# A change to a kernel

A Trainium2 kernel in raw Bass for eight cores. Each change is traced through the code before it is run; then its result is given, and at the end why.

## The inputs

From the reference program:

~~~python
kernel_name = 'mk_recurrent_d1_jaxref_1024_9d6f33'
def setup_inputs(seed: int = 0):
    np.random.seed(seed)
    _w = jnp.asarray
    def _L0_attn_setup():
        import jax, jax.numpy as jnp
        import numpy as np
        D_MODEL = 1024
        N_HEADS = 16
        D_K = D_MODEL // N_HEADS
        THETA = 10000.0
        EPS = 1e-08
        def _apply_rope(t):
            s = t.shape[-2]
            pos = jnp.arange(s, dtype=jnp.float32)
            kidx = jnp.arange(D_K // 2, dtype=jnp.float32)
            ang = pos[:, None] / THETA ** (2.0 * kidx / D_K)
            cos, sin = (jnp.cos(ang), jnp.sin(ang))
            x1 = t[..., 0::2]
            x2 = t[..., 1::2]
            r1 = cos * x1 - sin * x2
            r2 = sin * x1 + cos * x2
            return jnp.stack([r1, r2], axis=-1).reshape(t.shape)
        def _my_softmax(x, axis):
            m = jnp.max(x, axis=axis, keepdims=True)
            e = jnp.exp(x - m)
            return e / (jnp.sum(e, axis=axis, keepdims=True) + EPS)
        key = jax.random.key(seed)
        ks = jax.random.split(key, 9)
        B, S = (4, 2048)
        x = jax.random.normal(ks[0], (B, S, D_MODEL), dtype=jnp.float32)
        scale = 0.02
        Wq = jax.random.normal(ks[1], (D_MODEL, D_MODEL), dtype=jnp.float32) * scale
        Wk = jax.random.normal(ks[2], (D_MODEL, D_MODEL), dtype=jnp.float32) * scale
        Wv = jax.random.normal(ks[3], (D_MODEL, D_MODEL), dtype=jnp.float32) * scale
        Wo = jax.random.normal(ks[4], (D_MODEL, D_MODEL), dtype=jnp.float32) * scale
        bq = jax.random.normal(ks[5], (D_MODEL,), dtype=jnp.float32) * scale
        bk = jax.random.normal(ks[6], (D_MODEL,), dtype=jnp.float32) * scale
        bv = jax.random.normal(ks[7], (D_MODEL,), dtype=jnp.float32) * scale
        bo = jax.random.normal(ks[8], (D_MODEL,), dtype=jnp.float32) * scale
        return {'x': x, 'Wq': Wq, 'bq': bq, 'Wk': Wk, 'bk': bk, 'Wv': Wv, 'bv': bv, 'Wo': Wo, 'bo': bo}
    _L0_attn_in = _L0_attn_setup()
    def _L0_ffn_setup():
        import jax, jax.numpy as jnp
        import numpy as np
        DIM = 1024
        HIDDEN = 3072
        SCALE = 1.0 / 127.0
        def _dequant(w_int, dtype):
            return w_int.astype(dtype) * jnp.asarray(SCALE, dtype)
        key = jax.random.key(seed)
        k_x, k_g, k_u, k_d = jax.random.split(key, 4)
        x = jax.random.normal(k_x, (4, 2048, DIM), dtype=jnp.float32)
        w_gate = jax.random.randint(k_g, (HIDDEN, DIM), -127, 128, dtype=jnp.int32)
        w_up = jax.random.randint(k_u, (HIDDEN, DIM), -127, 128, dtype=jnp.int32)
        w_down = jax.random.randint(k_d, (DIM, HIDDEN), -127, 128, dtype=jnp.int32)
        return {'x': x, 'w_gate': w_gate, 'w_up': w_up, 'w_down': w_down}
    _L0_ffn_in = _L0_ffn_setup()
    _d = {
        "L0_attn_x": _L0_attn_in["x"],
        "L0_attn_Wq": _L0_attn_in["Wq"],
        "L0_attn_bq": _L0_attn_in["bq"],
        "L0_attn_Wk": _L0_attn_in["Wk"],
        "L0_attn_bk": _L0_attn_in["bk"],
        "L0_attn_Wv": _L0_attn_in["Wv"],
        "L0_attn_bv": _L0_attn_in["bv"],
        "L0_attn_Wo": _L0_attn_in["Wo"],
        "L0_attn_bo": _L0_attn_in["bo"],
        "L0_ffn_w_gate": _L0_ffn_in["w_gate"],
        "L0_ffn_w_up": _L0_ffn_in["w_up"],
        "L0_ffn_w_down": _L0_ffn_in["w_down"],
    }
    _x0 = _d["L0_attn_x"]
    _d["L0_attn_x"] = jax.random.normal(jax.random.fold_in(jax.random.key(seed), 1), (8, 4096, 1024), dtype=_x0.dtype)
    del _x0
    return _d
~~~

## The kernel

This version passes the check below. Parts that the changes do not touch are left out, as marked.

~~~python
import contextlib
import numpy as np
import ml_dtypes
import concourse.bass as bass
import concourse.mybir as mybir
from concourse.bass_utils import run_bass_kernel_spmd
F32 = mybir.dt.float32
BF16 = mybir.dt.bfloat16
I32 = mybir.dt.int32
AF = mybir.ActivationFunctionType
ALU = mybir.AluOpType
D = 1024
NH = 16
DK = 64
NG = 8
HID = 3072
# ... lines 17 to 29 stand in the diff
        self.steps = [(g, it, i) for g in range(NG) for it in range(nIT) for i in range(4 * it + 3)]
        self.n = len(self.steps)
        self.first = {}
# ... lines 33 to 72 stand in the diff
                due.append(self.first[2 * g, tt] - 5)
                early.append(self.first[2 * g - 1, 0] + 6 if g > 0 else -99)
            elif kind == "T":
# ... lines 76 to 81 left out
        for k in reversed(range(len(due))):
            run = min(run, due[k])
# ... lines 84 to 138 stand in the diff
    nJT = S // 128
    plan = Plan(nIT)
    NSTEP = plan.n
    NGRP = NG * nIT
# ... lines 143 to 152 stand in the diff
    wk_l = nc.dram_tensor("wk_l", [NG, 128, D], F32, kind="ExternalInput").ap()
    wv_l = nc.dram_tensor("wv_l", [NG // 2, 128, 2 * D], F32, kind="ExternalInput").ap()
    wo_l = nc.dram_tensor("wo_l", [128, NDC * D], F32, kind="ExternalInput").ap()
    bq_l = nc.dram_tensor("bq_l", [128, NG], F32, kind="ExternalInput").ap()
    bk_l = nc.dram_tensor("bk_l", [128, NG], F32, kind="ExternalInput").ap()
    bo_l = nc.dram_tensor("bo_l", [128, NDC], F32, kind="ExternalInput").ap()
    bv_l = nc.dram_tensor("bv_l", [1, D], F32, kind="ExternalInput").ap()
    ctab_d = nc.dram_tensor("ctab", [128, S], BF16, kind="ExternalInput").ap()
    stab_d = nc.dram_tensor("stab", [128, S], BF16, kind="ExternalInput").ap()
    tri_d = nc.dram_tensor("tri", [128, 256], BF16, kind="ExternalInput").ap()
    id_d = nc.dram_tensor("ident", [128, 128], BF16, kind="ExternalInput").ap()
# ... lines 164 to 168 left out
    with stack:
        sb = lambda name, shape, dt: stack.enter_context(nc.sbuf_tensor(name, shape, dt)).ap()
        sem = lambda name: stack.enter_context(nc.semaphore(name))
        xnT = sb("xnT", [128, NDC * S], BF16)
# ... lines 173 to 181 stand in the diff
        bvb = sb("bvb", [128, D], F32)
        tri = sb("tri_s", [128, 256], BF16)
        idn = sb("id_s", [128, 128], BF16)
        bqs = sb("bqs", [128, NG], F32)
        bks = sb("bks", [128, NG], F32)
        bos = sb("bos", [128, NDC], F32)
# ... lines 188 to 192 left out
        rden = sb("rden", [128, 16], F32)
        epsv = sb("epsv", [128, 1], F32)
        ctab, stab = tabs[:, 0:S], tabs[:, S:2 * S]
# ... lines 196 to 207 stand in the diff
        UA, UB, TD, RB = [nrm[:, i * 1024:(i + 1) * 1024].bitcast(F32) for i in range(4)]
        cb = [cbs[:, i * 512:(i + 1) * 512] for i in range(2)]
        NW = 9
        W = [lnx[:, i * 1024:(i + 1) * 1024] for i in range(NW)]
# ... lines 212 to 219 left out
        CC = stack.enter_context(nc.psum_tensor("CC", [128, 1024], F32)).ap()
        FF = stack.enter_context(nc.psum_tensor("FF", [128, 1024], F32)).ap()
        Sl = [SS[:, i * 1024:(i + 1) * 1024] for i in range(2)]
        C = [CC[:, i * 512:(i + 1) * 512] for i in range(2)]
        F = [FF[:, i * 512:(i + 1) * 512] for i in range(2)]
# ... lines 225 to 240 stand in the diff
        s_conv = sem("s_conv")
        s_wo = sem("s_wo")
        s_w = [sem(f"s_w{i}") for i in range(NW)]
        s_wdone, s_o = sem("s_wdone"), sem("s_o")
        s_sg, s_h, s_g2, s_prod = sem("s_sg"), sem("s_h"), sem("s_g2"), sem("s_prod")
        s_tp, s_add = sem("s_tp"), sem("s_add")
        s_ct = [sem("s_ct0"), sem("s_ct1")]
        s_xr = [sem(f"s_xr{i}") for i in range(6)]
        s_st = [sem(f"s_st{i}") for i in range(6)]
        xnT4 = xnT.rearrange("p (a r c) -> p a r c", a=NDC, r=nRT, c=128)
        xnT3 = xnT.rearrange("p (a s) -> p a s", a=NDC, s=S)
        V4 = [v.rearrange("p (t b c) -> p t b c", t=nJT, b=3, c=64) for v in Vs]
        tri3 = tri.rearrange("p (h c) -> p h c", h=2, c=128)
        P3 = [p.rearrange("p (h c) -> p h c", h=2, c=512) for p in P]
# ... lines 255 to 262 stand in the diff
            @block.gpsimd
            def _(pool):
                pool.dma_start(out=wq_s[0], in_=wq_l[0]).then_inc(s_wq[0], 16)
                pool.dma_start(out=wk_s[0], in_=wk_l[0]).then_inc(s_wk[0], 16)
                pool.memset(epsv, 1e-5).then_inc(s_one, 1)
                pool.dma_start(out=wv_s, in_=wv_l[0]).then_inc(s_wv, 16)
                pool.memset(V4[0][:, :, 1, :], 1.0).then_inc(s_one, 1)
                pool.memset(V4[1][:, :, 1, :], 1.0).then_inc(s_one, 1)
                pool.dma_start(out=wq_s[1], in_=wq_l[1]).then_inc(s_wq[1], 16)
                pool.dma_start(out=wk_s[1], in_=wk_l[1]).then_inc(s_wk[1], 16)
                pool.wait_ge(s_xnb, nRT)
                pool.memset(V4[2][:, :, 1, :], 1.0).then_inc(s_one, 1)
# ... lines 275 to 286 stand in the diff
                pool.dma_start(out=wo_s, in_=wo_l).then_inc(s_wo, 16)
                def load_context(t):
# ... lines 289 to 297 stand in the diff
                def load_x(rt):
                    if rt >= 6:
# ... lines 300 to 306 stand in the diff
                    if t + 1 < nIT:
                        load_context(t + 1)
# ... lines 309 to 316 left out
                for i in range(6):
                    pool.wait_ge(s_st[i], 16 * len(range(i, nRT, 6)))
            @block.sync
            def _(sp):
                def load_x(rt):
                    if rt >= 6:
                        sp.wait_ge(s_xnb, rt - 5)
                    sp.dma_start(out=xl[rt % 6], in_=xin[rt * 128:(rt + 1) * 128, :]).then_inc(s_x[rt % 6], 16)
                def load_weight(n):
# ... lines 326 to 334 stand in the diff
                sp.dma_start(out=stab, in_=stab_d).then_inc(s_tab, 16)
                load_x(4)
# ... lines 337 to 405 stand in the diff
                        g, it, i = plan.steps[s + 1]
                        if s + 1 >= 2:
                            pe.wait_ge(s_exp, s)
                        if i == 0:
                            pe.wait_ge(s_rope, plan.rope_at["Q", g, it] + 1)
                        if i == 4 * it:
                            pe.wait_ge(s_rope, plan.rope_at["K", g, it] + 1)
                        tiles = key_tiles(it, i)
                        q = Qs[plan.group_index(g, it) % 10]
                        for k, (j, w, r, off) in enumerate(tiles):
                            for h in range(2):
                                mm = pe.matmul(Sl[(s + 1) % 2][:, h * 512 + off:h * 512 + off + w],
                                               Ks[g % 2][64 * h:64 * h + 64, j * 128:(j + 1) * 128],
                                               q[64 * h:64 * h + 64, r:r + w],
                                               start=True, stop=True, skip_group_check=True,
                                               tile_position=(64 * h, 0))
                                if k == len(tiles) - 1:
# ... lines 423 to 456 stand in the diff
                        t, k = divmod(n - 6, 64)
                        if k < 48 and k % 2 == 0:
# ... lines 459 to 461 left out
                        elif k % 2 == 0:
                            pe.wait_ge(s_prod, NDC * t + (k - 48) // 2 + 1)
                        else:
                            pe.wait_ge(s_g2, NDC * t + (k - 48) // 2 + 1)
                    return bank[n % 6]
                def output_transposes(rt):
                    pe.wait_ge(s_prod, NDC * (rt // 4 + 1))
# ... lines 469 to 476 left out
                for t in range(nIT):
                    for hc in range(NHC):
                        for part in range(2):
# ... lines 480 to 482 left out
                            for d in range(NDC):
                                mm = pe.matmul(b, W[n % NW][:, d * 128:(d + 1) * 128],
# ... lines 485 to 489 left out
                    for oc in range(NDC):
# ... lines 491 to 500 left out
                        for j in range(3):
# ... lines 502 to 505 left out
                            for k in range(8):
                                mm = pe.matmul(b, W[n % NW][:, k * 128:(k + 1) * 128],
                                               hid[:, (8 * j + k) * 512:(8 * j + k + 1) * 512],
                                               start=(j == 0 and k == 0), stop=(j == 2 and k == 7),
                                               skip_group_check=True)
# ... lines 511 to 514 left out
            def _(act):
# ... lines 516 to 519 left out
                for s in SLOTS:
                    for rt in rt_at.get(s + 4, []):
                        q = rt % 4
                        act.wait_ge(s_aggr, rt + 1)
                        act.activation(lnlg[:, q:q + 1], lnag[:, 2 * q + 1:2 * q + 2], AF.Ln,
                                       bias=epsv).then_inc(s_lnl, 1)
                        act.wait_ge(s_lnl, rt + 1)
                        act.activation(lnsc[:, q:q + 1], lnlg[:, q:q + 1], AF.Exp, scale=-0.5).then_inc(s_rstd, 1)
# ... lines 528 to 547 stand in the diff
                        n = NHC * t + hc
                        act.wait_ge(s_wdone, NWT * t + 2 * hc + 1)
# ... lines 550 to 556 stand in the diff
                        n = NDC * t + oc
                        act.wait_ge(s_wdone, NWT * t + 2 * NHC + 3 * oc + 3)
                        if n >= 4:
                            act.wait_ge(s_prod, n - 3)
                        else:
                            act.wait_ge(s_rope, NROPE)
# ... lines 563 to 565 left out
            def _(dve):
                rt_at = {}
                for rt, s in plan.t_slot.items():
# ... lines 569 to 575 stand in the diff
                        m = dve.tensor_mul(p[:, :, 384:512], p[:, :, 384:512], tri3)
                    m.then_inc(s_mask, 1)
                def context_evict(G):
# ... lines 579 to 585 stand in the diff
                    dve.transpose(TD[0:64, :], UA[64:128, :]).then_inc(s_den, 1)
                    dve.transpose(TD[64:128, :], UB[0:64, :]).then_inc(s_den, 1)
                    dve.wait_ge(s_den, 2 * G + 2)
                    dve.reciprocal(rden, TD3[:, :, 0]).then_inc(s_rec, 1)
                    dve.wait_ge(s_rec, G + 1)
                    dve.transpose(RB3, rden.unsqueeze(2).broadcast_to([128, 16, 32])).then_inc(s_rb, 1)
                    dve.wait_ge(s_rb, G + 1)
                    if G >= 2:
                        dve.wait_ge(s_cst[G % 2], 16 * (G // 2))
# ... lines 595 to 625 stand in the diff
                            og, ot = divmod(G - 10, nIT)
                            dve.wait_ge(s_qk, 2 * (plan.first[og, ot] + 4 * ot + 3))
                    else:
# ... lines 629 to 641 stand in the diff
                    dve.wait_ge(s_x[rt % 6], 16 * (rt // 6 + 1))
# ... lines 643 to 646 left out
                def ln_shift(rt):
                    q = rt % 4
# ... lines 649 to 679 stand in the diff
                        dve.wait_ge(s_sg, n + 1)
# ... lines 681 to 685 left out
                    for oc in range(NDC):
# ... lines 687 to 690 left out
                        dve.scalar_tensor_tensor(prod[:, oc * 512:(oc + 1) * 512],
                                                 bank[(64 * t + 48 + 2 * oc) % 6], bos[:, oc:oc + 1], gdn[n % 4],
                                                 ALU.add, ALU.mult).then_inc(s_prod, 1)
# ... lines 694 to 696 left out
def _perm():
# ... lines 698 to 704 stand in the diff
    wq = np.ascontiguousarray(np.asarray(Wq, dtype=np.float32)[pi])
    wk = np.ascontiguousarray(np.asarray(Wk, dtype=np.float32)[pi])
# ... lines 707 to 725 left out
    pos = np.arange(S, dtype=np.float32)
    kidx = np.arange(32, dtype=np.float32)
# ... lines 728 to 735 stand in the diff
    d["tri"] = np.ascontiguousarray(np.concatenate([tri, tri], 1)).astype(ml_dtypes.bfloat16)
    d["ident"] = np.eye(128, dtype=np.float32).astype(ml_dtypes.bfloat16)
    return d
def kernel(L0_attn_x, L0_attn_Wq, L0_attn_bq, L0_attn_Wk, L0_attn_bk, L0_attn_Wv,
# ... lines 740 to 742 left out
    Bn, S, _ = x.shape
# ... lines 744 to 750 left out
~~~

## The check

Each version is built for the chip and then run in the instruction-level simulator with its race detector on. The run must end, and the outputs must be finite and agree with the reference within bounds. A version can fail by a data race, a semaphore race, a deadlock, NaN or inf, wrong values, a read of memory that it has not written, or a refusal by the build. The simulator fills memory that was never written with NaN and refuses most reads of bytes that still belong to an earlier tile. The race detector takes semaphore waits and drains, with what follows from them, as order. Queue order serves between TensorE's matmuls and transposes, except in the row-tile case below; on another engine it does not order a compute instruction's write after an earlier compute instruction's read, whatever the distance. It also counts as data races, when nothing orders them, two engines on one PSUM bank and 32-partition quadrant, reads included; two matmuls from different row tiles of one tiling mode into one bank and quadrant; and two Pool instructions in which different Q7 cores both read or both write the same 16 partitions, the cores being counted from each operand's start partition. A wait on an engine's compute instruction covers its earlier compute instructions. Most reads of SBUF or PSUM bytes last written under another tensor's name are refused, padding included.

## Change 1, to the kernel above

~~~diff
--- before.py
+++ after.py
@@ -17,13 +17,18 @@
 NHC = HID // 128
 NDC = D // 128
 NWT = 2 * NHC + 3 * NDC
-FULL_NS = 1024
+SWAP = [(i + 16) % 32 for i in range(32)]
 def key_tiles(it, i):
     if i < 4 * it:
         return [(i, 512, 0, 0)]
     return {0: [(4 * it, 512, 0, 0)],
             1: [(4 * it + 1, 384, 128, 0), (4 * it + 3, 128, 384, 384)],
             2: [(4 * it + 2, 256, 256, 0)]}[i - 4 * it]
+def context_blocks(it):
+    if it == 0:
+        return [(5, [0, 1, 2])]
+    return ([(5, [0, 1, 2, 3])] + [(i + 3, [i, i + 1]) for i in range(4, 4 * it, 2)]
+            + [(4 * it + 4, [4 * it, 4 * it + 1, 4 * it + 2])])
 class Plan:
     def __init__(self, nIT):
         self.nIT = nIT
@@ -33,40 +38,46 @@
         for s, (g, it, i) in enumerate(self.steps):
             if i == 0:
                 self.first[g, it] = s
-        self.pv = {}
-        for s, (g, it, i) in enumerate(self.steps):
-            lag = i + (2 if i >= 4 * it else 1)
-            slot = self.first[g, it] + max(lag, 4 + i // 2)
-            self.pv.setdefault(slot, []).append(s)
-        self.last_slot = max(self.pv)
-        self.pv_slot = {s: slot for slot, l in self.pv.items() for s in l}
+        self.halves, self.half_at, self.freed, self.group_end, self.end_slot = [], {}, {}, {}, {}
+        for g in range(NG):
+            for it in range(nIT):
+                blocks = context_blocks(it)
+                b = self.first[g, it]
+                for n, (slot, steps) in enumerate(blocks):
+                    for second in range(2):
+                        self.half_at.setdefault(b + slot + second, []).append(len(self.halves))
+                        self.halves.append(([b + i for i in steps], second, n == 0, n == len(blocks) - 1))
+                    for i in steps:
+                        self.freed[b + i] = len(self.halves)
+                self.group_end[self.group_index(g, it)] = len(self.halves)
+                self.end_slot.setdefault(b + slot + 1, []).append(self.group_index(g, it))
+        self.last_slot = max(self.half_at)
         self.first_slot = -16
         self._order(nIT)
         self._place(nIT)
     def group_index(self, g, it):
         return g * self.nIT + it
     def _order(self, nIT):
-        f = [("T", 0, 0, r) for r in range(4)]
-        f += [("Q", 0, 0, 0), ("T", 0, 1, 0), ("K", 0, 0, 0), ("T", 0, 1, 1),
-              ("V", 0, 0, 0), ("T", 0, 1, 2), ("V", 0, 0, 1), ("T", 0, 1, 3),
-              ("Q", 0, 1, 0), ("K", 0, 1, 0), ("V", 0, 1, 0), ("V", 0, 1, 1)]
+        f = [("T", 0, 0, 0), ("T", 0, 0, 1),
+             ("P", 0, 0, 0), ("T", 0, 1, 0), ("V", 0, 0, 0), ("T", 0, 1, 1), ("V", 0, 0, 1),
+             ("P", 0, 1, 0), ("V", 0, 1, 0), ("V", 0, 1, 1)]
         for tt in range(2, nIT):
-            f += [("T", 0, tt, r) for r in range(4)]
-            f += [("Q", 0, tt, 0), ("K", 0, tt, 0), ("V", 0, tt, 0), ("V", 0, tt, 1)]
+            f += [("T", 0, tt, 0), ("T", 0, tt, 1),
+                  ("P", 0, tt, 0), ("V", 0, tt, 0), ("V", 0, tt, 1)]
         for g in range(1, NG):
             for tt in range(nIT):
-                f += [("Q", g, tt, 0), ("K", g, tt, 0)]
+                f += [("P", g, tt, 0)]
                 if g % 2 == 0:
                     f += [("V", g // 2, tt, 0), ("V", g // 2, tt, 1)]
         self.fill = f
         self.at = {k: n for n, k in enumerate(f)}
         self.rope_at = {}
         for n, (kind, g, tt, _) in enumerate(f):
-            if kind in "QK":
-                self.rope_at[kind, g, tt] = len(self.rope_at)
+            if kind == "P":
+                self.rope_at["Q", g, tt] = len(self.rope_at)
+                self.rope_at["K", g, tt] = len(self.rope_at)
     def _place(self, nIT):
-        cost = {"T": 8 * 64, "Q": 8 * 216, "K": 8 * 216, "V": 16 * 108}
-        units = {"T": 8, "Q": 8, "K": 8, "V": 16}
+        cost = {"T": 16 * 64, "P": 16 * 216, "V": 16 * 108}
         due, early = [], []
         for kind, g, tt, part in self.fill:
             if kind == "V":
@@ -84,55 +95,54 @@
             due[k] = run
         self.fill_units, self.fill_done, self.t_slot = {}, {}, {}
         n = 0
-        for s in (-11, -10, -9, -8, -7, -6, -5, -4, -3, -2, -1):
-            take = 1 if s < -7 else 2 if s < -3 else 1
-            for _ in range(take):
-                if s == -11:
-                    break
-                self._put(n, s, units)
-                n += 1
+        for s in (-10, -9, -8, -7, -6, -5, -4, -3):
+            self._put(n, s)
+            n += 1
         pe = {}
         for s, (g, it, i) in enumerate(self.steps):
             ns = sum(w for _, w, _, _ in key_tiles(it, i)) * 216 // 512
             pe[s - 1] = pe.get(s - 1, 0) + ns
-            pe[self.pv_slot[s]] = pe.get(self.pv_slot[s], 0) + 2 * ns
+        for slot, ks in self.half_at.items():
+            for k in ks:
+                for p in self.halves[k][0]:
+                    _, it, i = self.steps[p]
+                    pe[slot] = pe.get(slot, 0) + sum(w for _, w, _, _ in key_tiles(it, i)) * 216 // 512
         done_units = 0
         acc = 0.0
+        ended = -9
         for s in range(0, self.n):
             level, need, base, t = 0.0, 0.0, 0.0, s
             for k in range(n, len(self.fill)):
-                part = units[self.fill[k][0]]
-                need += cost[self.fill[k][0]] * ((part - done_units) / part if k == n else 1.0)
+                need += cost[self.fill[k][0]] * ((16 - done_units) / 16 if k == n else 1.0)
                 while t <= max(due[k], s):
                     base += pe.get(t, 0)
                     t += 1
                 level = max(level, (need + base) / (t - s))
             acc += level - pe.get(s, 0)
-            tok = 0
-            while n < len(self.fill) and acc > 0 and early[n] <= s:
-                kind = self.fill[n][0]
-                if kind == "T" and tok:
-                    break
-                acc -= cost[kind] / units[kind]
+            while n < len(self.fill) and acc > 0 and early[n] <= s and ended < s - 1:
+                acc -= cost[self.fill[n][0]] / 16
                 done_units += 1
                 self.fill_units[s] = self.fill_units.get(s, 0) + 1
-                if done_units == units[kind]:
-                    self.fill_done.setdefault(s, []).append(n)
-                    if kind == "T":
-                        self.t_slot[4 * self.fill[n][2] + self.fill[n][3]] = s
-                        tok = 1
+                if done_units == 8:
+                    break
+                if done_units == 16:
+                    self.fill_done[s] = [n]
+                    ended = s
+                    if self.fill[n][0] == "T":
+                        self._tokens(n, s)
                     n, done_units = n + 1, 0
             if n == len(self.fill) or early[n] > s:
                 acc = 0.0
-            acc = min(max(acc, -800.0), 800.0)
+            acc = min(max(acc, -800.0), 2400.0)
         assert n == len(self.fill), (n, len(self.fill))
-        self.level = pe
-    def _put(self, n, s, units):
-        kind, g, tt, r = self.fill[n]
-        self.fill_units[s] = self.fill_units.get(s, 0) + units[kind]
-        self.fill_done.setdefault(s, []).append(n)
-        if kind == "T":
-            self.t_slot[4 * tt + r] = s
+    def _put(self, n, s):
+        self.fill_units[s] = 16
+        self.fill_done[s] = [n]
+        if self.fill[n][0] == "T":
+            self._tokens(n, s)
+    def _tokens(self, n, s):
+        for k in range(2):
+            self.t_slot[4 * self.fill[n][2] + 2 * self.fill[n][3] + k] = s
 def build_program(S):
     nIT = S // 512
     nRT = S // 128
@@ -143,10 +153,6 @@
     NFILL = len(plan.fill)
     NROPE = len(plan.rope_at)
     SLOTS = range(plan.first_slot, plan.last_slot + 4)
-    end_slot = {}
-    for s, (g, it, i) in enumerate(plan.steps):
-        if i == 4 * it + 2:
-            end_slot.setdefault(plan.pv_slot[s], []).append(plan.group_index(g, it))
     nc = bass.Bass("TRN2", target_bir_lowering=False)
     xin = nc.dram_tensor("x", [S, D], F32, kind="ExternalInput").ap()
     wq_l = nc.dram_tensor("wq_l", [NG, 128, D], F32, kind="ExternalInput").ap()
@@ -173,9 +179,9 @@
         tabs = sb("tabs", [128, 2 * S], BF16)
         QK = sb("QK", [128, 10 * 512 + 2 * S], BF16)
         VT = sb("VT", [128, 3 * nJT * 192], BF16)
-        PR = sb("PR", [128, 6 * 1024], BF16)
+        PR = sb("PR", [128, 8 * 1024], BF16)
         wqk = sb("wqk", [128, 6 * 1024], BF16)
-        rsc = sb("rsc", [128, 8 * 512], BF16)
+        rsc = sb("rsc", [128, 4 * 512], BF16)
         lnx = sb("lnx", [128, 9 * 1024], BF16)
         nrm = sb("nrm", [128, 4 * 1024], BF16)
         cbs = sb("cbs", [128, 1024], BF16)
@@ -196,12 +202,12 @@
         Qs = [QK[:, i * 512:(i + 1) * 512] for i in range(10)]
         Ks = [QK[:, 5120 + i * S:5120 + (i + 1) * S] for i in range(2)]
         Vs = [VT[:, i * nJT * 192:(i + 1) * nJT * 192] for i in range(3)]
-        P = [PR[:, i * 1024:(i + 1) * 1024] for i in range(6)]
+        P = [PR[:, i * 1024:(i + 1) * 1024] for i in range(8)]
         wq_s = [wqk[:, i * 1024:(i + 1) * 1024] for i in range(2)]
         wk_s = [wqk[:, 2048 + i * 1024:2048 + (i + 1) * 1024] for i in range(2)]
         wv_s = wqk[:, 4096:6144]
-        qe = [rsc[:, i * 512:(i + 1) * 512] for i in range(4)]
-        qs = [rsc[:, 2048 + i * 512:2048 + (i + 1) * 512] for i in range(4)]
+        qe = [rsc[:, i * 512:(i + 1) * 512] for i in range(2)]
+        qs = [rsc[:, 1024 + i * 512:1024 + (i + 1) * 512] for i in range(2)]
         xl = ([lnx[:, i * 2048:(i + 1) * 2048].bitcast(F32) for i in range(3)]
               + [Vs[2][:, i * 2048:(i + 1) * 2048].bitcast(F32) for i in range(3)])
         xnb = [lnx[:, 6144 + i * 1024:6144 + (i + 1) * 1024] for i in range(3)]
@@ -225,16 +231,15 @@
         F_bf = [f.bitcast(BF16) for f in F]
         bank = F + [SS[:, i * 512:(i + 1) * 512] for i in range(4)]
         tpb = [c.bitcast(BF16) for c in C]
-        s_tab, s_small, s_one = sem("s_tab"), sem("s_small"), sem("s_one")
+        s_id, s_tab, s_small, s_one = sem("s_id"), sem("s_tab"), sem("s_small"), sem("s_one")
         s_wq, s_wk = [sem("s_wq0"), sem("s_wq1")], [sem("s_wk0"), sem("s_wk1")]
         s_wv = sem("s_wv")
         s_x = [sem(f"s_x{i}") for i in range(6)]
         s_bn, s_aggr, s_lnl, s_rstd = sem("s_bn"), sem("s_aggr"), sem("s_lnl"), sem("s_rstd")
         s_nmr, s_xnb = sem("s_nmr"), sem("s_xnb")
-        s_fill, s_fev = sem("s_fill"), sem("s_fev")
-        s_swap = [sem(f"s_swap{i}") for i in range(4)]
-        s_rcos, s_rsin, s_rope = sem("s_rcos"), sem("s_rsin"), sem("s_rope")
-        s_qk, s_exp, s_mask, s_pv = sem("s_qk"), sem("s_exp"), sem("s_mask"), sem("s_pv")
+        s_fhalf, s_fill, s_fev = sem("s_fhalf"), sem("s_fill"), sem("s_fev")
+        s_rsh, s_rcos, s_rsin, s_rope = sem("s_rsh"), sem("s_rcos"), sem("s_rsin"), sem("s_rope")
+        s_qk, s_exp, s_mask = sem("s_qk"), sem("s_exp"), sem("s_mask")
         s_ctx, s_cev = sem("s_ctx"), sem("s_cev")
         s_den, s_rec, s_rb, s_cn = sem("s_den"), sem("s_rec"), sem("s_rb"), sem("s_cn")
         s_cst = [sem("s_cst0"), sem("s_cst1")]
@@ -255,8 +260,6 @@
         Sl3 = [p.rearrange("p (h c) -> p h c", h=2, c=512) for p in Sl]
         TD3 = TD.rearrange("p (b c) -> p b c", b=16, c=32)
         RB3 = RB.rearrange("p (b c) -> p b c", b=16, c=32)
-        def swapped_after(m):
-            return 64 * (m // 4 + 1)
         def masks_before(g, it):
             return plan.group_index(g, it) * 3
         with nc.Block() as block:
@@ -275,12 +278,14 @@
                 conv = list(range(NWT))
                 for g in range(NG):
                     for w in conv[12 * g:12 * g + 12]:
+                        if w > 0:
+                            pool.wait_ge(s_conv, 16 * w)
                         pool.dma_start(out=wsc[w], in_=wf_l[w]).then_inc(s_conv, 16)
                     if g % 2 == 0 and g + 2 < NG:
-                        pool.wait_ge(s_fill, plan.at["V", g // 2, nIT - 1, 1] + 1)
+                        pool.wait_ge(s_fill, 2 * plan.at["V", g // 2, nIT - 1, 1] + 2)
                         pool.dma_start(out=wv_s, in_=wv_l[g // 2 + 1]).then_inc(s_wv, 16)
                     if g + 2 < NG:
-                        pool.wait_ge(s_fill, plan.at["K", g, nIT - 1, 0] + 1)
+                        pool.wait_ge(s_fill, 2 * plan.at["P", g, nIT - 1, 0] + 2)
                         pool.dma_start(out=wq_s[g % 2], in_=wq_l[g + 2]).then_inc(s_wq[g % 2], 16)
                         pool.dma_start(out=wk_s[g % 2], in_=wk_l[g + 2]).then_inc(s_wk[g % 2], 16)
                 pool.wait_ge(s_rope, NROPE)
@@ -289,9 +294,9 @@
                     G = (NG - 1) * nIT + t
                     pool.wait_ge(s_cst[t % 2], 16 * (G // 2 + 1))
                     if t == 0:
-                        pool.wait_ge(s_fill, NFILL)
+                        pool.wait_ge(s_fill, 2 * NFILL)
                     elif t == 1:
-                        pool.wait_ge(s_ctx, 2 * NGRP)
+                        pool.wait_ge(s_ctx, 2 * plan.group_end[NGRP - 1])
                     else:
                         pool.wait_ge(s_o, NDC * (t - 1))
                     pool.dma_start(out=ctile[t % 2], in_=ctx_d[t].rearrange("p g c -> p (g c)")).then_inc(s_ct[t % 2], 16)
@@ -300,7 +305,7 @@
                         pool.wait_ge(s_st[rt % 6], 16 * (rt // 6))
                     pool.dma_start(out=xr[rt % 6], in_=xin[rt * 128:(rt + 1) * 128, :]).then_inc(s_xr[rt % 6], 16)
                 load_context(0)
-                pool.wait_ge(s_ctx, 2 * NGRP)
+                pool.wait_ge(s_ctx, 2 * plan.group_end[NGRP - 1])
                 for rt in range(6):
                     load_x(rt)
                 for t in range(nIT):
@@ -326,9 +331,10 @@
                     if n >= NW:
                         sp.wait_ge(s_wdone, n - NW + 1)
                     sp.dma_start(out=W[n % NW], in_=wsc[n % NWT]).then_inc(s_w[n % NW], 16)
+                sp.dma_start(out=idn, in_=id_d).then_inc(s_id, 16)
                 for rt in range(4):
                     load_x(rt)
-                for dst, src in ((idn, id_d), (tri, tri_d), (bqs, bq_l), (bks, bk_l), (bos, bo_l),
+                for dst, src in ((tri, tri_d), (bqs, bq_l), (bks, bk_l), (bos, bo_l),
                                  (bvb, bv_l.broadcast_to([128, D]))):
                     sp.dma_start(out=dst, in_=src).then_inc(s_small, 16)
                 sp.dma_start(out=ctab, in_=ctab_d).then_inc(s_tab, 16)
@@ -337,69 +343,71 @@
                 load_x(5)
                 for s in SLOTS:
                     for n in plan.fill_done.get(s, []):
-                        kind, g, tt, part = plan.fill[n]
-                        if kind in "QK":
-                            m = plan.rope_at[kind, g, tt]
-                            sp.wait_ge(s_fev, n + 1)
-                            if m >= 4:
-                                sp.wait_ge(s_rope, m - 3)
-                            for d0, s0 in ((0, 32), (32, 0), (64, 96), (96, 64)):
-                                sp.dma_start(out=qs[m % 4][d0:d0 + 32, :],
-                                             in_=qe[m % 4][s0:s0 + 32, :]).then_inc(s_swap[m % 4], 16)
-                        elif kind == "T" and 4 * tt + part + 6 < nRT:
-                            load_x(4 * tt + part + 6)
-                    for G in end_slot.get(s - 2, []):
+                        kind, g, tt, half = plan.fill[n]
+                        for rt in range(4 * tt + 2 * half + 6, 4 * tt + 2 * half + 8):
+                            if kind == "T" and rt < nRT:
+                                load_x(rt)
+                    for G in plan.end_slot.get(s - 2, []):
                         g, it = divmod(G, nIT)
                         sp.wait_ge(s_cn, 2 * G + 2)
                         sp.dma_start(out=ctx_d[it][:, g, :], in_=cb[G % 2]).then_inc(s_cst[G % 2], 16)
                     if s == NSTEP - 30:
                         sp.wait_ge(s_conv, 16 * NWT)
-                        sp.wait_ge(s_fill, plan.at["T", 0, nIT - 1, 3] + 1)
+                        sp.wait_ge(s_fill, 2 * plan.at["T", 0, nIT - 1, 1] + 2)
                         for n in range(NW):
                             load_weight(n)
                 for n in range(NW, nIT * NWT):
                     load_weight(n)
             @block.tensor
             def _(pe):
+                def half_rows(h, out, w, x, start, stop):
+                    r = slice(64 * h, 64 * h + 64)
+                    return pe.matmul(out, w[r], x[r], start=start, stop=stop, skip_group_check=True,
+                                     tile_position=(64 * h, 0))
                 def fill():
-                    for n, (kind, g, tt, part) in enumerate(plan.fill):
-                        b = F[n % 2]
-                        if n >= 2:
-                            pe.wait_ge(s_fev, n - 1)
+                    halves_done = 0
+                    for n, (kind, g, tt, half) in enumerate(plan.fill):
+                        if n >= 1:
+                            pe.wait_ge(s_fev, 2 * n)
+                        rt = 4 * tt + 2 * half
                         if kind == "T":
-                            rt = 4 * tt + part
-                            pe.wait_ge(s_xnb, rt + 1)
-                            for d in range(NDC):
-                                mm = pe.transpose(F_bf[n % 2][:, d * 128:(d + 1) * 128],
-                                                  xnb[rt % 3][:, d * 128:(d + 1) * 128], idn)
-                                if d == NDC - 1:
-                                    mm.then_inc(s_fill, 1)
-                                yield
-                            continue
-                        if g == 0:
-                            pe.wait_ge(s_fev, plan.at["T", 0, tt, 3] + 1)
-                        if kind == "V":
-                            pe.wait_ge(s_wv, 16 * (g + 1))
                             for k in range(2):
-                                rt = 4 * tt + 2 * part + k
+                                pe.wait_ge(s_xnb, rt + k + 1)
                                 for d in range(NDC):
-                                    mm = pe.matmul(b[:, k * 256:(k + 1) * 256], xnT4[:, d, rt, :],
-                                                   wv_s[:, d * 256:(d + 1) * 256],
-                                                   start=(d == 0), stop=(d == NDC - 1), skip_group_check=True)
-                                    if k == 1 and d == NDC - 1:
+                                    mm = pe.transpose(F_bf[k][:, d * 128:(d + 1) * 128],
+                                                      xnb[(rt + k) % 3][:, d * 128:(d + 1) * 128], idn)
+                                    if d == NDC - 1:
                                         mm.then_inc(s_fill, 1)
                                     yield
                             continue
-                        w = wq_s[g % 2] if kind == "Q" else wk_s[g % 2]
-                        pe.wait_ge((s_wq if kind == "Q" else s_wk)[g % 2], 16 * (g // 2 + 1))
-                        for d in range(NDC):
-                            mm = pe.matmul(b, w[:, d * 128:(d + 1) * 128],
-                                           xnT3[:, d, tt * 512:(tt + 1) * 512],
-                                           start=(d == 0), stop=(d == NDC - 1), skip_group_check=True)
-                            if d == NDC - 1:
-                                mm.then_inc(s_fill, 1)
-                            yield
-                pe.wait_ge(s_small, 96)
+                        if g == 0:
+                            pe.wait_ge(s_fev, 2 * plan.at["T", 0, tt, 1] + 2)
+                        if kind == "V":
+                            pe.wait_ge(s_wv, 16 * (g + 1))
+                        else:
+                            pe.wait_ge(s_wq[g % 2], 16 * (g // 2 + 1))
+                            pe.wait_ge(s_wk[g % 2], 16 * (g // 2 + 1))
+                        for second in range(2):
+                            if second:
+                                halves_done += 2
+                                pe.wait_ge(s_fhalf, halves_done)
+                            for d in range(NDC):
+                                if kind == "V":
+                                    o = [f[:, 0:256] for f in F]
+                                    w = [xnT4[:, d, rt, :], xnT4[:, d, rt + 1, :]]
+                                    x = wv_s[:, d * 256:(d + 1) * 256]
+                                else:
+                                    o = F
+                                    w = [wq_s[g % 2][:, d * 128:(d + 1) * 128], wk_s[g % 2][:, d * 128:(d + 1) * 128]]
+                                    x = xnT3[:, d, tt * 512:(tt + 1) * 512]
+                                start, stop = not second and d == 0, second == 1 and d == NDC - 1
+                                m0 = half_rows(second, o[0], w[0], x, start, stop)
+                                m1 = half_rows(1 - second, o[1], w[1], x, start, stop)
+                                if d == NDC - 1:
+                                    m0.then_inc(s_fill if second else s_fhalf, 1)
+                                    m1.then_inc(s_fill if second else s_fhalf, 1)
+                                yield
+                pe.wait_ge(s_id, 16)
                 filler = fill()
                 for s in SLOTS:
                     if 0 <= s + 1 < NSTEP:
@@ -423,34 +431,33 @@
                                     mm.then_inc(s_qk, 1)
                     for _ in range(plan.fill_units.get(s, 0)):
                         next(filler)
-                    for p in plan.pv.get(s, []):
-                        g, it, i = plan.steps[p]
+                    for k in plan.half_at.get(s, []):
+                        ps, second, first, last = plan.halves[k]
+                        g, it, _ = plan.steps[ps[0]]
                         G = plan.group_index(g, it)
-                        pe.wait_ge(s_exp, p + 1)
-                        if i == 0 and G > 0:
+                        if k > 0:
+                            pe.wait_ge(s_ctx, 2 * k)
+                        pe.wait_ge(s_exp, ps[-1] + 1)
+                        if first and not second and G > 0:
                             pe.wait_ge(s_cev, 2 * G)
-                        if i == 0 and it == 0:
+                        if first and it == 0:
                             pe.wait_ge(s_one, 4 if g == 2 else 3)
-                        if i >= 4 * it:
-                            pe.wait_ge(s_mask, masks_before(g, it) + i - 4 * it + 1)
-                        if i == 4 * it:
-                            pe.wait_ge(s_fev, plan.at["V", g // 2, it, 1] + 1)
-                        tiles = key_tiles(it, i)
-                        last = i == 4 * it + 2
-                        for h in range(2):
-                            for k, (j, w, r, off) in enumerate(tiles):
-                                mm = pe.matmul(C[h][:, r:r + w],
-                                               Vs[g % 3][:, j * 192 + 64 * h:j * 192 + 64 * h + 128],
-                                               P[p % 6][:, h * 512 + off:h * 512 + off + w],
-                                               start=(i == 0), stop=(last and k == len(tiles) - 1),
-                                               skip_group_check=True)
-                            if last:
-                                mm.then_inc(s_ctx, 1)
-                        if not last:
-                            mm.then_inc(s_pv, 1)
+                        if last:
+                            pe.wait_ge(s_mask, masks_before(g, it) + 3)
+                            pe.wait_ge(s_fev, 2 * plan.at["V", g // 2, it, 1] + 2)
+                        for p in ps:
+                            i = plan.steps[p][2]
+                            for j, w, r, off in key_tiles(it, i):
+                                for h in range(2):
+                                    mm = half_rows(h ^ second, C[h][:, r:r + w],
+                                                   Vs[g % 3][:, j * 192 + 64 * h:j * 192 + 64 * h + 128],
+                                                   P[p % 8][:, h * 512 + off:h * 512 + off + w],
+                                                   i == 0 and not second, False)
+                                    if p == ps[-1] and j == key_tiles(it, i)[-1][0]:
+                                        mm.then_inc(s_ctx, 1)
                 def group_bank(n):
                     if n < 2:
-                        pe.wait_ge(s_fev, NFILL)
+                        pe.wait_ge(s_fev, 2 * NFILL)
                     elif n < 6:
                         pe.wait_ge(s_exp, NSTEP)
                     else:
@@ -528,20 +535,16 @@
                     for rt in rt_at.get(s + 2, []):
                         act.wait_ge(s_nmr, rt + 1)
                         if rt >= 3:
-                            act.wait_ge(s_fill, plan.at["T", 0, (rt - 3) // 4, (rt - 3) % 4] + 1)
+                            act.wait_ge(s_fill, 2 * plan.at["T", 0, (rt - 3) // 4, (rt - 3) % 4 // 2] + (rt - 3) % 2 + 1)
                         act.activation(xnb[rt % 3], xl[rt % 6], AF.Identity, bias=lnbi[:, rt % 4:rt % 4 + 1],
                                        scale=lnsc[:, rt % 4:rt % 4 + 1]).then_inc(s_xnb, 1)
                     if 0 <= s < NSTEP:
                         g, it, i = plan.steps[s]
                         act.wait_ge(s_qk, 2 * s + 2)
-                        if s >= 6:
-                            G = plan.group_index(*plan.steps[s - 6][:2])
-                            if plan.steps[s - 6][2] == 4 * plan.steps[s - 6][1] + 2:
-                                act.wait_ge(s_ctx, 2 * G + 2)
-                            else:
-                                act.wait_ge(s_pv, s - 6 + 1 - G)
+                        if s >= 8:
+                            act.wait_ge(s_ctx, 2 * plan.freed[s - 8])
                         w = 256 if i == 4 * it + 2 else 512
-                        act.activation(P3[s % 6][:, :, 0:w], Sl3[s % 2][:, :, 0:w], AF.Exp,
+                        act.activation(P3[s % 8][:, :, 0:w], Sl3[s % 2][:, :, 0:w], AF.Exp,
                                        scale=0.125).then_inc(s_exp, 1)
                 for t in range(nIT):
                     for hc in range(NHC):
@@ -550,7 +553,7 @@
                         if n >= 4:
                             act.wait_ge(s_h, n - 3)
                         elif n == 0:
-                            act.wait_ge(s_ctx, 2 * NGRP)
+                            act.wait_ge(s_ctx, 2 * plan.group_end[NGRP - 1])
                         act.activation(sgr[n % 4], bank[(64 * t + 2 * hc) % 6], AF.Silu,
                                        scale=1.0 / 127.0).then_inc(s_sg, 1)
                     for oc in range(NDC):
@@ -569,7 +572,7 @@
                     rt_at.setdefault(s, []).append(rt)
                 def mask(s):
                     g, it, i = plan.steps[s]
-                    p = P3[s % 6]
+                    p = P3[s % 8]
                     dve.wait_ge(s_exp, s + 1)
                     m = dve.tensor_mul(p[:, :, 0:128], p[:, :, 0:128], tri3)
                     if i == 4 * it + 1:
@@ -579,7 +582,7 @@
                     if G > 0:
                         dve.wait_ge(s_cn, 2 * G)
                     for h, u in ((0, UA), (1, UB)):
-                        dve.wait_ge(s_ctx, 2 * G + h + 1)
+                        dve.wait_ge(s_ctx, 2 * plan.group_end[G])
                         dve.tensor_copy(u, C[h]).then_inc(s_cev, 1)
                 def normalize(G):
                     dve.wait_ge(s_cev, 2 * G + 2)
@@ -595,31 +598,33 @@
                     dve.tensor_mul(cb[G % 2][0:64, :], UA[0:64, :], RB[0:64, :]).then_inc(s_cn, 1)
                     dve.tensor_mul(cb[G % 2][64:128, :], UB[64:128, :], RB[64:128, :]).then_inc(s_cn, 1)
                 def fill_evict(n):
-                    kind, g, tt, part = plan.fill[n]
-                    dve.wait_ge(s_fill, n + 1)
+                    kind, g, tt, half = plan.fill[n]
+                    dve.wait_ge(s_fill, 2 * n + 2)
                     if kind == "T":
-                        dve.tensor_copy(xnT4[:, :, 4 * tt + part, :],
-                                        F_bf[n % 2].rearrange("p (a c) -> p a c", a=NDC, c=128)).then_inc(s_fev, 1)
+                        for k in range(2):
+                            dve.tensor_copy(xnT4[:, :, 4 * tt + 2 * half + k, :],
+                                            F_bf[k].rearrange("p (a c) -> p a c", a=NDC, c=128)).then_inc(s_fev, 1)
                     elif kind == "V":
-                        ps = F[n % 2].rearrange("p (r g h c) -> p r g h c", r=2, g=2, h=2, c=64)
+                        ps = FF.rearrange("p (r z g h c) -> p r z g h c", r=2, z=2, g=2, h=2, c=64)[:, :, 0]
                         for gi in range(2):
                             v = 2 * g + gi
-                            if tt == 0 and part == 0 and v >= 3:
-                                dve.wait_ge(s_ctx, 2 * (v - 2) * nIT)
+                            if tt == 0 and half == 0 and v >= 3:
+                                dve.wait_ge(s_ctx, 2 * plan.group_end[(v - 2) * nIT - 1])
                             bias = bvb[:, v * 128:(v + 1) * 128].rearrange("p (h c) -> p h c", h=2, c=64)
-                            e = dve.tensor_add(V4[v % 3][:, 4 * tt + 2 * part:4 * tt + 2 * part + 2, 0:3:2, :],
-                                               ps[:, :, gi, :, :],
-                                               bias.unsqueeze(1).broadcast_to([128, 2, 2, 64]))
-                        e.then_inc(s_fev, 1)
+                            dve.tensor_add(V4[v % 3][:, 4 * tt + 2 * half:4 * tt + 2 * half + 2, 0:3:2, :],
+                                           ps[:, :, gi, :, :],
+                                           bias.unsqueeze(1).broadcast_to([128, 2, 2, 64])).then_inc(s_fev, 1)
                     else:
-                        m = plan.rope_at[kind, g, tt]
-                        bias = bqs if kind == "Q" else bks
-                        dve.tensor_scalar(qe[m % 4], F[n % 2], bias[:, g:g + 1], None, ALU.add).then_inc(s_fev, 1)
-                def rope(n):
-                    kind, g, tt, _ = plan.fill[n]
-                    m = plan.rope_at[kind, g, tt]
+                        for k, (what, bias) in enumerate((("Q", bqs), ("K", bks))):
+                            m = plan.rope_at[what, g, tt]
+                            if m >= 2:
+                                dve.wait_ge(s_rope, m - 1)
+                            dve.tensor_scalar(qe[m % 2], F[k], bias[:, g:g + 1], None, ALU.add).then_inc(s_fev, 1)
+                def rope(what, n):
+                    _, g, tt, _ = plan.fill[n]
+                    m = plan.rope_at[what, g, tt]
                     cols = slice(tt * 512, tt * 512 + 512)
-                    if kind == "Q":
+                    if what == "Q":
                         G = plan.group_index(g, tt)
                         dst = Qs[G % 10]
                         if G >= 10:
@@ -629,13 +634,14 @@
                         dst = Ks[g % 2][:, cols]
                         if g >= 2:
                             dve.wait_ge(s_qk, 2 * plan.first[g - 1, 0])
-                    dve.wait_ge(s_fev, n + 1)
-                    dve.tensor_mul(dst, qe[m % 4], ctab[:, cols]).then_inc(s_rcos, 1)
-                    dve.wait_ge(s_swap[m % 4], swapped_after(m))
-                    dve.tensor_mul(qs[m % 4], qs[m % 4], stab[:, cols]).then_inc(s_rsin, 1)
+                    dve.wait_ge(s_fev, 2 * n + (1 if what == "Q" else 2))
+                    dve.stream_shuffle(qs[m % 2], qe[m % 2], SWAP).then_inc(s_rsh, 1)
+                    dve.tensor_mul(dst, qe[m % 2], ctab[:, cols]).then_inc(s_rcos, 1)
+                    dve.wait_ge(s_rsh, m + 1)
+                    dve.tensor_mul(qs[m % 2], qs[m % 2], stab[:, cols]).then_inc(s_rsin, 1)
                     dve.wait_ge(s_rcos, m + 1)
                     dve.wait_ge(s_rsin, m + 1)
-                    dve.tensor_add(dst, dst, qs[m % 4]).then_inc(s_rope, 1)
+                    dve.tensor_add(dst, dst, qs[m % 2]).then_inc(s_rope, 1)
                 def ln_stats(rt):
                     q = rt % 4
                     st = lnst[:, 12 * (rt % 2):12 * (rt % 2) + 12]
@@ -649,31 +655,35 @@
                     dve.wait_ge(s_rstd, rt + 1)
                     dve.scalar_tensor_tensor(lnbi[:, q:q + 1], lnag[:, 2 * q:2 * q + 1], -1.0, lnsc[:, q:q + 1],
                                              ALU.mult, ALU.mult).then_inc(s_nmr, 1)
-                dve.wait_ge(s_small, 96)
-                dve.wait_ge(s_one, 3)
                 for s in SLOTS:
                     if 0 <= s < NSTEP and plan.steps[s][2] >= 4 * plan.steps[s][1]:
                         mask(s)
-                    for G in end_slot.get(s, []):
+                    for G in plan.end_slot.get(s, []):
                         context_evict(G)
                     for n in plan.fill_done.get(s, []):
+                        if n == plan.at["P", 0, 0, 0]:
+                            dve.wait_ge(s_small, 80)
+                            dve.wait_ge(s_one, 3)
                         fill_evict(n)
                     for rt in rt_at.get(s + 3, []):
                         ln_shift(rt)
                     for rt in rt_at.get(s + 5, []):
                         ln_stats(rt)
-                    for n in plan.fill_done.get(s - 3, []):
-                        if plan.fill[n][0] in "QK":
-                            if plan.fill[n][:3] == ("Q", 0, 0):
+                    for n in plan.fill_done.get(s - 1, []):
+                        if plan.fill[n][0] == "P":
+                            if n == plan.at["P", 0, 0, 0]:
                                 dve.wait_ge(s_tab, 32)
-                            rope(n)
-                    for G in end_slot.get(s - 1, []):
+                            rope("Q", n)
+                    for n in plan.fill_done.get(s - 2, []):
+                        if plan.fill[n][0] == "P":
+                            rope("K", n)
+                    for G in plan.end_slot.get(s - 1, []):
                         normalize(G)
                 def output_add(rt):
                     dve.wait_ge(s_tp, rt + 1)
                     dve.wait_ge(s_xr[rt % 6], 16 * (rt // 6 + 1))
                     dve.tensor_add(xr[rt % 6], xr[rt % 6], tpb[rt % 2]).then_inc(s_add, 1)
-                dve.wait_ge(s_ctx, 2 * NGRP)
+                dve.wait_ge(s_ctx, 2 * plan.group_end[NGRP - 1])
                 for t in range(nIT):
                     for hc in range(NHC):
                         n = NHC * t + hc
@@ -698,7 +708,7 @@
     idx = np.zeros(D, dtype=np.int64)
     for h in range(NH):
         for r in range(DK):
-            idx[h * DK + r] = h * DK + (2 * r if r < 32 else 2 * (r - 32) + 1)
+            idx[h * DK + r] = h * DK + 2 * (16 * (r // 32) + r % 16) + (r % 32) // 16
     return idx
 def _host_prep(S, Wq, bq, Wk, bk, Wv, bv, Wo, bo, w_gate, w_up, w_down):
     pi = _perm()
@@ -728,8 +738,8 @@
     ang = (pos[:, None] / (10000.0 ** (2.0 * kidx / 64.0))[None, :]).astype(np.float32)
     cp = np.cos(ang).T.astype(np.float32)
     sp = np.sin(ang).T.astype(np.float32)
-    c64 = np.concatenate([cp, cp], 0)
-    s64 = np.concatenate([-sp, sp], 0)
+    c64 = np.concatenate([cp[0:16], cp[0:16], cp[16:32], cp[16:32]], 0)
+    s64 = np.concatenate([-sp[0:16], sp[0:16], -sp[16:32], sp[16:32]], 0)
     d["ctab"] = np.ascontiguousarray(np.concatenate([c64, c64], 0)).astype(ml_dtypes.bfloat16)
     d["stab"] = np.ascontiguousarray(np.concatenate([s64, s64], 0)).astype(ml_dtypes.bfloat16)
     tri = np.triu(np.ones((128, 128), np.float32))
~~~

### Trace

1. Hunks in order:
- `SWAP` replaces `FULL_NS`, and `context_blocks` is added.
- Plan gets `halves`, `half_at`, `freed`, `group_end`, `end_slot`. Fills become two-token `T`, joint `P` (Q and K) and `V`, 16 units each. The prologue becomes slots -10..-3, one fill each. The steady loop gets `if done_units == 8: break` and `ended < s - 1`.
- `PR` grows from 6 to 8 KiB-column blocks; `rsc` halves to two `qe` and two `qs`.
- Semaphores: `s_id`, `s_fhalf` and `s_rsh` are new; `s_swap` and `s_pv` go.
- Pool: chained `s_conv`, and `s_fill` counts doubled.
- SP: `idn` moved first under `s_id`; the swap DMAs are removed.
- PE: `half_rows` row tiles in `fill` and in the context product.
- ACT: `P3[s % 8]` and the wait `2 * plan.freed[s - 8]`.
- DVE: doubled fill counts, `stream_shuffle`, and rope split over two slots.
- Host: `_perm`, `c64` and `s64` rearranged.

2. SBUF: `PR` adds 2 x 1024 x 2 = 4096 bytes per partition and `rsc` drops 4 x 512 x 2 = 4096. The net is zero.

3. Row tiles in `fill`. First pass: `half_rows(0, F[0])` and `half_rows(1, F[1])`; second pass: rows swapped. Could two row tiles meet in one bank? Inside a pass each bank gets one row tile. Between passes stands `pe.wait_ge(s_fhalf, halves_done)`; both last matmuls of the first pass add 1, so 2 per P or V fill, equal to `halves_done += 2`. The next fill waits `s_fev >= 2 * n`, and every kind of fill adds 2 to `s_fev`. The start flag sits on the first matmul of each bank only, and the second pass accumulates there. Closed.

4. Row tiles in the context product. `half_rows(h ^ second, C[h], ...)` follows the same scheme, with `pe.wait_ge(s_ctx, 2 * k)` before half k. Each half must add 2: `p == ps[-1]` with the last `j`, for both `h`, gives 2. Are the halves issued in index order? For `it` = 1 the slots are 5, 6 and 8, 9 from b; the next group starts at b+7 and first issues at b+12. For `it` = 0 they are 5, 6, and the next group's first are 8, 9. Order holds. `start` is true only for `i == 0 and not second`, where the tile is 512 wide and M is 128, so it covers the whole bank as the Trainium skill's PSUM page describes the zero region.

5. Exp ring of eight. Exp of step s waits `freed[s - 8]`. PE at slot s waits `s_exp >= s`, so exp s-1, so step s-9 freed by halves issued at slot s-1 or earlier. Step b+0 is freed at slot b+6, needed by b+8; for `it` >= 1 step b+4*it at b+4*it+5, needed by b+4*it+8. No cycle there.

6. DVE rope. `qe[m % 2]` is overwritten after `s_rope >= m - 1`, which covers rope m-2 and its reads of `qe` and `qs`. The shuffle precedes `s_rsh >= m + 1`, which gates the in-place multiply. The exchange by 16 stays in a 32-partition quadrant; the new `idx` puts even members at r%32 < 16 and odd ones after, and `c64` and `s64` follow. `s_small` now has five DMAs, 80; `idn` has its own 16. These counts agree.

7. Rate of the fill schedule. Does every score find its rope already placed? S = 4096 gives nIT = 8. The fill list starts: 0 T00, 1 T01, 2 P(0,0), 3 T10, 4 V00, 5 T11, 6 V01, 7 P(0,1), 8 V(0,1,0), 9 V(0,1,1), 10 T(0,2,0), 11 T(0,2,1), 12 P(0,2). The prologue loops over eight slots, so it places n = 0..7 and nothing more.

8. Steady loop, with `acc` and `early` always as favourable as possible:
- s = 0: `ended` is -9; units 1..8, then `break`.
- s = 1: units 9..16, n = 8 done, `ended` = 1, loop leaves as 1 < 0 is false.
- s = 2: 1 < 1 is false, nothing.
- s = 3, 4: n = 9 done, `ended` = 4. Slot 5 idle.
- s = 6, 7: n = 10. Slot 8 idle.
- s = 9, 10: n = 11. Slot 11 idle.
- s = 12, 13: n = 12, P(0,2).
So a fill costs three slots at least, and P(0,2) cannot finish before slot 13. `acc` or `early` could only delay it, so the unprinted due lines do not matter.

9. When is P(0,2) needed? `steps` holds 4*it+3 entries per `it`: three for `it` = 0 and seven for `it` = 1, so `first[0, 2]` = 10. PE takes `plan.steps[s + 1]` at the head of slot s, hence step 10 = (0, 2, 0) at slot 9. There `if i == 0: pe.wait_ge(s_rope, plan.rope_at["Q", g, it] + 1)`. `rope_at`: Q00 0, K00 1, Q01 2, K01 3, Q02 4. The wait is for 5.

10. Who brings `s_rope` to 5? Each `rope` call adds 1. P(0,0) and P(0,1) give 4. The fifth is `rope("Q", 12)`, which needs `s_fev >= 25`, from `fill_evict(12)`, which waits `s_fill >= 26`. Those increments come from PE matmuls reached by `next(filler)` at slots 12 and 13, behind PE's own wait at slot 9. PE waits on work later in its own queue.

11. Could something else run the fill earlier? The printed filler advance is `for _ in range(plan.fill_units.get(s, 0))`, after the scores in the slot. `assert n == len(self.fill)` tests only the end of the list: about 1088 steps hold the remaining fills at three slots each, so the plan can be built without showing the fault.

12. Is anything met before slot 9? `s_rope >= 3` for Q(0,1) at slot 2 is met by n = 7 at slot -3, roped on DVE in slots -2 and -1. The first context halves at slots 5 and 6 need V(0,0,1), n = 6, done. LayerNorm `xnb` reuse for rt 3 waits `s_fill >= 1`, the eighth transpose of T00, the last of its first token tile. No race appears in this stretch.

13. Weighing: the PSUM row-tile changes and the buffer rings close by their waits. The schedule cap leaves P(0,2) at slot 13 while PE requires it at slot 9, on every schedule. The forecast is that PE stops at step 10's score wait and the other engines stop behind it.

Verdict before the run: it deadlocks (chance of passing: 4 in 100).

### Result

The version deadlocked.

~~~text
DeadlockException: Deadlock detected!
simulate(): machine quiescent with 5 timeline(s) still parked — deadlock:
  Core 0: DVE waits for PE, PE waits for DVE.
  Core 0: DVE is stuck at I-27874 (EventSemaphore, just before kernel.py:605): s_fill (Sem122) is 22 and must be >= 24. PE I-2119 (Matmult, kernel.py:377) would add 1, but comes 12 instructions after I-2107, where PE is stuck; 265 more instructions would add to it.
  Core 0: PE is stuck at I-2107 (EventSemaphore, just before kernel.py:425): s_rope (Sem127) is 4 and must be >= 5. DVE I-27904 (TensorTensor, kernel.py:644) would add 1, but comes 30 instructions after I-27874, where DVE is stuck; 123 more instructions would add to it.
  Core 0: PL is stuck at I-54 (EventSemaphore, just before kernel.py:277): s_xnb (Sem120) is 12 and must be >= 32. ACT I-23591 (Activation, kernel.py:539) would add 1, but comes 40 instructions after I-23551, where ACT is stuck; 19 more instructions would add to it.
  Core 0: SP is stuck at I-420 (EventSemaphore, just before kernel.py:353): s_cn (Sem136) is 2 and must be >= 4. DVE I-27895 (TensorTensor, kernel.py:598) would add 1, but comes 21 instructions after I-27874, where DVE is stuck; 125 more instructions would add to it.
  Core 0: ACT is stuck at I-23551 (EventSemaphore, just before kernel.py:547): s_qk (Sem128) is 20 and must be >= 22. PE I-2108 (Matmult, kernel.py:425) would add 1, but comes 1 instruction after I-2107, where PE is stuck; 2155 more instructions would add to it.
~~~

## Trying a fix

Steps 8 to 10: PE at `s_rope` 4 of 5 is step 10's score; DVE at `s_fill` 22 of 24 is `fill_evict(11)`. P(0,3) and P(0,4) would also be late. The three-slot spacing protects the `qe` ring, so the prologue must place seven more fills, with LayerNorm starting earlier.

~~~diff
--- before.py
+++ after.py
@@ -53,5 +53,5 @@
                 self.end_slot.setdefault(b + slot + 1, []).append(self.group_index(g, it))
         self.last_slot = max(self.half_at)
-        self.first_slot = -16
+        self.first_slot = -23
         self._order(nIT)
         self._place(nIT)
@@ -96,5 +96,5 @@
         self.fill_units, self.fill_done, self.t_slot = {}, {}, {}
         n = 0
-        for s in (-10, -9, -8, -7, -6, -5, -4, -3):
+        for s in range(-17, -2):
             self._put(n, s)
             n += 1
~~~

Fills 0 to 14 now precede slot 0, so P(0,2) ends at slot -5. The cap lets P(0,3) end by slot 7, P(0,4) by 22 and P(0,5) by 37, before their scores at 20, 35 and 54. Statistics start at slot -22, inside SLOTS. The risk is the pacing over the left-out due and early lines, a thinly spread T fill, or a later race that the deadlock hid. Chance of passing: 66 in 100.

The patched version passed the check.

The pass confirms that starting fills earlier removes the deadlock and that the row tiles and rings hold in the simulator; the patched version was not run on a chip. It cures, giving up the overlap of seven fills with attention steps. "must place seven more fills" is too strong: by the cap, four end P(0,3) at 16 and P(0,4) at 31. "protects the `qe` ring" is inexact: `s_rope` waits protect it; spacing keeps them satisfiable.

## Why change 1 failed

Rule, from the code and message: an increment that a wait depends on must not stand behind that wait in the same queue. Before the change the steady loop had no half-fill `break` and no idle slot, and `setdefault` let several fills end in one slot, so work could catch up with its due slot. A chip would hang too (not run); the Trainium skill's hang page names unsatisfiable waits as a cause.

The trace in hindsight. Steps 8 to 10 decided it, and they hold. The message adds that DVE stops one fill earlier than the chain traced, at fill 11's eviction, not at fill 12's 26. Step 8 set `acc` and `early` as favourable as possible, so the left-out `due` lines could not overturn it. The first run stops at slot 9, so only the passing run of the patched version bears on the later behaviour of the row tiles and the eight-slot ring.

To carry over. When a planner's per-slot limit on filler work changes, recompute the earliest slot of each item and compare it with the slot where the same in-order engine first waits for its result. An assertion that all items get placed does not test this.
